# A change to a kernel

A Trainium2 kernel in raw Bass for eight cores. Each change is traced through the code before it is run; then its result is given, and at the end why.

## The inputs

From the reference program:

~~~python
kernel_name = 'mk_macaron_d1_jaxref_1024_383fa0'
~~~

The reference program's inputs, by name, type and shape, before any split over the cores:

~~~text
L0_attn_tokens: float32 [8, 2048, 1024]
L0_attn_Wq: float32 [1024, 1024]
L0_attn_bq: float32 [1024]
L0_attn_Wk: float32 [1024, 1024]
L0_attn_bk: float32 [1024]
L0_attn_Wv: float32 [1024, 1024]
L0_attn_bv: float32 [1024]
L0_attn_Wo: float32 [1024, 1024]
L0_attn_bo: float32 [1024]
L0_attn_dist_scale: float32 []
L0_attn_W1: float32 [1024, 4096]
L0_attn_b1: float32 [4096]
L0_attn_W2: float32 [4096, 1024]
L0_attn_b2: float32 [1024]
L0_attn_ln1_g: float32 [1024]
L0_attn_ln1_b: float32 [1024]
L0_attn_ln2_g: float32 [1024]
L0_attn_ln2_b: float32 [1024]
L0_ffn_Ws1: float32 [1024, 512]
L0_ffn_Ws2: float32 [512, 1024]
L0_ffn_W1: float32 [8, 1024, 512]
L0_ffn_W2: float32 [8, 512, 1024]
L0_ffn_Wr: float32 [1024, 8]
~~~

## The kernel

This version passes the check below. Parts that the changes do not touch are left out, as marked.

~~~python
import contextlib
import itertools
import numpy as np
import concourse.bass as bass
import concourse.mybir as mybir
from concourse.bass_utils import run_bass_kernel_spmd
F32 = mybir.dt.float32
BF16 = mybir.dt.bfloat16
I32 = mybir.dt.int32
AF = mybir.ActivationFunctionType
ALU = mybir.AluOpType
AX = mybir.AxisListType
T = 2048
D = 1024
NDC = 8
# ... lines 16 to 27 left out
def as8(a):
    return a.rearrange("p (c f) -> p c f", c=8)
class Once:
    def __init__(self, eng, before=None):
        self.eng = eng
        self.met = dict(before or {})
    def wait_ge(self, sem, v):
        if v > 0 and self.met.get(sem.num, 0) < v:
            self.eng.wait_ge(sem, v)
            self.met[sem.num] = v
# ... lines 38 to 57 left out
        self.up, self.logit, self.relu, self.square, self.lt = (
            one("up"), one("logit"), one("relu"), one("square"), one("lt"))
# ... lines 60 to 69 left out
        self.d_y = many("d_y", 4)
        self.d_tr = many("d_tr", 2)
        self.d_xt = many("d_xt", 4)
        self.d_xn3 = one("d_xn3")
        self.d_out = many("d_out", 4)
        self.sc, self.exp, self.pm, self.pv = one("sc"), one("exp"), one("pm"), one("pv")
        self.den, self.rec, self.at = one("den"), one("rec"), one("at")
        self.fill, self.half = one("fill"), one("half")
# ... lines 78 to 80 left out
        self.xn3, self.sq3 = one("xn3"), one("sq3")
# ... lines 82 to 86 left out
        self.w1, self.w2, self.x, self.st = many("w1", "w2", "x", "st")
        self.up, self.relu, self.hs, self.down, self.acc, self.sum = many("up", "relu", "hs", "down", "acc", "sum")
# ... lines 89 to 92 left out
class Kern:
    def __init__(self, nc, es):
        self.nc = nc
        def din(name, shape, dtype=F32):
            return nc.dram_tensor(name, shape, dtype, kind="ExternalInput").ap()
        def dint(name, shape, dtype):
            return nc.dram_tensor(name, shape, dtype, kind="Internal").ap()
# ... lines 100 to 117 left out
        self.out_d = nc.dram_tensor("out", [T, D], F32, kind="ExternalOutput").ap()
        self.wcS1 = dint("wcS1", [128, 4096], BF16)
        self.wcS2 = dint("wcS2", [128, 4096], BF16)
        self.wcWo = dint("wcWo", [2, 128, 4096], BF16)
        self.wcW1 = dint("wcW1", [8, 128, 4096], BF16)
# ... lines 123 to 128 stand in the diff
        self.KT = sb("KT", [128, 8 * T], BF16)
        self.VV = sb("VV", [128, VCOLS], BF16)
        self.QP = sb("QP", [128, 8 * 1024], BF16)
# ... lines 132 to 134 left out
        self.HT = sb("HT", [128, 8 * 512], BF16)
        self.HT3 = self.HT[:, :].rearrange("p (c t) -> p c t", c=8)
        self.H1 = sb("H1", [128, 16 * 512], BF16)
        self.Y = sb("Y", [128, 4 * D], F32)
        self.XT = sb("XT", [128, D], F32)
        self.SG = sb("SG", [128, 2 * D], BF16)
# ... lines 141 to 144 left out
        self.wr = sb("wr", [128, 72], BF16)
# ... lines 146 to 187 left out
    def bank(self, i):
        return self.PS[:, 512 * i:512 * (i + 1)]
# ... lines 190 to 207 left out
    def ytile(self, tt):
        return self.Y[:, D * tt:D * tt + D]
# ... lines 210 to 216 left out
        lo, step = vbase(j), 256 if j == 0 else 192
        return self.VV[:, lo:lo + 8 * step].rearrange("p (q c) -> p q c", c=step)[:, :, 64:step - 64]
    def v_dst(self, j, hh):
        lo, step = vbase(j), 256 if j == 0 else 192
# ... lines 221 to 225 left out
        o = 256 * (h // 2) + 128 * (h % 2)
        return self.VV[0:h, o:o + 128]
    def q_of(self, p):
# ... lines 229 to 234 stand in the diff
    def __init__(self):
        self.stat = {}
# ... lines 237 to 266 left out
class Op:
    def __init__(self, name, on, behind, rank, late):
        self.name = name
        self.on = on
        self.behind = behind
        self.rank = rank
        self.late = late
        self.missing = 0
        self.seq = 0
        self.ready = 0.0
# ... lines 277 to 282 stand in the diff
        self.heirs = {}
        self.fills = []
        self.fill_share = []
        self.bank_of = {}
# ... lines 287 to 294 left out
    def op(self, name, on, behind, rank=2, late=0.0):
        o = Op(name, dict(on), list(behind), rank, late)
        o.seq = len(self.ops)
        self.ops[name] = o
        return o
    def attention(self):
        for n in range(512):
            tb, p, uc = n // 128, (n // 16) % 8, n % 16
            g = n // 16
            if n % 2 == 0:
                behind = [("exp", n - 1)] if n else []
# ... lines 306 to 309 left out
            behind = [("scores", n - n % 2)] + ([("pv", n - 4)] if n > 3 else [])
            self.op(("exp", n), {"ACT": 1.018}, behind, 3)
            self.op(("mul", n), {"DVE": 0.69}, [("exp", n)], 3)
            behind = [("mul", n)] + ([("norm", g - 1)] if uc == 0 and g else [])
            self.op(("pv", n), {"PE": 0.431}, behind)
            if uc == 15:
                self.op(("rec", g), {"ACT": 1.93}, [("pv", n)] + ([("norm", g - 1)] if g else []), 0)
                behind = [("rec", g)] + ([("wo_row", tb - 1, 3, 1)] if p == 0 and tb else [])
                self.op(("norm", g), {"DVE": 1.41}, behind, 0)
            if tb and uc == 0:
                behind = [("scores", 16 * (g - 3) - 2), ("q_store", tb, p)]
                self.op(("q_load", g), {"SP": 0.7}, behind + ([("q_load", g - 1)] if g > 8 else []), 1, late=2.5)
    def product(self, key, mms, behind, outs, share):
        for i, (name, length, more) in enumerate(mms):
            self.fills.append((name, length, list(more) + (list(behind) if i == 0 else []), i == 0, i == len(mms) - 1,
                               key))
        for name, on, more, rank in outs:
            self.op(name, on, [mms[-1][0]] + list(more), rank)
        self.freed_by[key] = outs[-1][0]
        self.fill_share.append((len(self.fills), share))
    def products(self):
        MM = 0.2165
        either = lambda a, d: {"ACT": a, "DVE": d}
        xn2 = []
        def proj(which, p, tq):
            behind = []
            if which == "q" and p >= 4:
                behind = [("load", ("Wq1",))]
            mms = [(("proj", which, p, tq, dc), MM, ()) for dc in range(NDC)]
            if which == "k":
                outs = [(("k_out", p, tq), either(0.69, 0.75), (), 1)]
            elif tq == 0:
                more = [("scores", 16 * (p - 3) - 2)] if p >= 4 else []
                outs = [(("q_out", p, tq), either(0.69, 0.75), more, 1)]
            else:
                k = len(self.q_order) % 4
                more = [("q_store",) + self.q_order[-4]] if len(self.q_order) >= 4 else []
# ... lines 347 to 366 left out
        for dh in range(2):
            mms = [(("row", dh, p), MM, ()) for p in range(8)]
            self.product(("row", dh), mms, [("load", ("wo", 0, dh))], [(("row_out", dh), {"DVE": 0.69},
                                                                        [("row_load",)], 1)], 0)
        for j in range(3):
            self.op(("split", j), {"DVE": 0.69 if j == 2 else 1.95}, [("split", j - 1)] if j else [("row_out", 1)], 3)
            self.op(("bo", j), {"SP": 0.6}, [("split", j)] + ([("bo", j - 1)] if j else []), 3, late=3.0)
        for q in later[14:]:
            proj("q", *q)
        self.y_after = xn2[-1]
        for p in range(4, 8):
# ... lines 378 to 389 stand in the diff
                    order = [(fg, fc, lo, 256) for lo in (0, 256) for fg in (0, 1, 2) for fc in range(4)] + order[12:]
# ... lines 391 to 396 stand in the diff
                order = [(dh, tt) for dh in range(2) for tt in range(4)]
                if fh == 1:
                    order = [(dh, tt) for tt in range(4) for dh in range(2)]
                for dh, tt in order:
                    mms = []
                    for g in range(16):
                        more = [("load", ("w2", b, dh, 2 * fh + g // 8))] if g % 8 == 0 else []
                        more += self.up_outs(b, fh, g)
# ... lines 405 to 434 stand in the diff
    @staticmethod
    def up_outs(b, fh, g):
        fg, fc = 4 * fh + g // 4, g % 4
        return [("up_out", b, fg, fc, lo) for lo in ((0, 256) if fg < 3 else (0,))]
    @staticmethod
    def dn_last(b, fh):
        return ("dn", b, fh, 1, 3, 15)
    def rows(self, b):
# ... lines 443 to 449 stand in the diff
                self.op(("stat_a", what, b, tt), dv(0.69), [first], 2)
                self.op(("stat_b", what, b, tt), dv(0.99), [("stat_a", what, b, tt)], 0)
        for tt in range(4):
            self.op(("l1_center", b, tt), dv(1.28), [("stat_b", "l1", b, tt), ("load", ("ga", b))], 2)
            self.op(("rs", "l1", b, tt), sg(0.49), [("stat_b", "l1", b, tt)], 0)
            more = [("l1_out", b, tt - 1)] if tt else []
# ... lines 456 to 469 stand in the diff
            self.op(("z", b, tt), dv(1.28), [("rs", "l2", b, tt), ("l2_center", b, tt), ("xb", b, tt)], 2)
            self.op(("l3_neg", b, tt), dv(0.15), [("stat_b", "l3", b, tt)], 2)
# ... lines 472 to 487 stand in the diff
        for fh in range(2):
            order += [("w1", fg) for fg in range(4 * fh, 4 * fh + 4)]
            order += [("w2", dh, fq) for dh in range(2) for fq in (2 * fh, 2 * fh + 1)]
        return order + [("s1",), ("s2",)]
    def used_up(self, name):
        kind = name[0]
        if kind == "Wq1":
            return self.proj_end
# ... lines 496 to 499 left out
        if kind == "w1":
            fg = name[2]
# ... lines 502 to 505 left out
        if kind == "s1":
            lo, hi = self.moe_parts(name[1])[-1]
            return ("s1", name[1], lo, hi, 3, 7)
        lo, hi = self.moe_parts(name[1])[-1]
        return ("s2", name[1], lo, 3, 1, 3)
    def loads(self):
# ... lines 512 to 514 left out
        for i, name in enumerate(order):
            if i < 2:
                behind = []
            elif i == 2:
                behind = [("proj", "k", 3, 3, 7)]
            elif i == 3:
                behind = [("proj", "q", 3, 3, 7)]
            else:
# ... lines 523 to 529 stand in the diff
    def run(self):
        end, waits = {}, {}
        pe = {}
        for name, length, behind, first, final, key in self.fills:
            pe[name] = self.op(name, {"PE": length}, behind)
        for o in self.ops.values():
            o.missing = len(set(o.behind))
            for x in set(o.behind):
# ... lines 538 to 543 left out
        stream = self.fills
        banks = {6: 0.0, 7: 0.0}
        self.bank_by = {6: None, 7: None}
        state = {"f": 0, "s": 0, "v": 0, "bank": None, "wide": False, "open": False}
# ... lines 548 to 556 stand in the diff
                return 1e9
            return total[tb] + (total[tb + 1] - total[tb] - ahead) * u / 64.0 + (head if tb == 0 else 0) * (1 - u / 64.0)
        def done(o, t):
            end[o.name] = t
            for h in self.heirs.get(o.name, ()):
# ... lines 562 to 569 left out
        def start(o, e, t):
# ... lines 571 to 573 left out
            length = o.on[e]
# ... lines 575 to 584 left out
        def tensor():
# ... lines 586 to 594 left out
            if state["f"] < len(stream):
                name, length, behind, first, final, key = stream[state["f"]]
                o = pe[name]
                if not o.missing:
                    t = max(o.ready, free["PE"])
                    if first:
                        known = [(max(x, 0.0), k) for k, x in banks.items() if x is not None]
                        if known:
                            x, k = min(known)
                            state["bank"] = k
# ... lines 605 to 608 left out
                return None
            t = min(c[0] for c in cand)
            now = {c[1]: c[2] for c in cand if c[0] <= t + 1e-9}
# ... lines 612 to 618 stand in the diff
                if not o.on:
                    done(o, o.ready + o.late)
                elif "PE" not in o.on:
                    for e in o.on:
                        waiting[e].append(o)
        keys = {x[0]: x for x in stream}
        outs = {v: k for k, v in self.freed_by.items()}
        while True:
# ... lines 627 to 662 left out
            else:
                name, length, behind, first, final, key = keys[o.name]
# ... lines 665 to 685 left out
        self.no = {}
        self.out = {}
        self.grp = {}
# ... lines 689 to 692 left out
        for name, length, behind, first, final, key in self.fills:
# ... lines 694 to 751 left out
def tensor_first(K, F, S, te, w):
    def v_half(j, hh):
# ... lines 754 to 762 left out
        for dc in range(NDC):
            m = te.matmul(K.bank(6 + hh), K.xnT2(dc, 128 * j, 128), wt[:, dc, :], start=dc == 0, stop=dc == 7,
                          skip_group_check=True)
        m.then_inc(S.v_mm, 1)
    wr = as8(K.wr[:, 0:64])
    for k in range(16 + VAL):
# ... lines 769 to 799 left out
        if on(DOWN):
# ... lines 801 to 804 left out
            for dh in range(2):
                w.wait_ge(S.add, 2 * i + dh - 2)
                for fc in range(4):
                    m = te.matmul(K.bank(3 + (2 * i + dh) % 3), K.hs1(b, fc)[:, 128 * tt:128 * tt + 128],
                                  K.ws2[:, fc, 512 * dh:512 * dh + 512], start=fc == 0, stop=fc == 3,
                                  skip_group_check=True)
# ... lines 811 to 813 left out
        if k - VAL == 14:
# ... lines 815 to 817 left out
            te.matmul(K.bank(2)[0:1, 0:1], K.fm[:, 0:1], K.ones[:, 0:1], start=True, stop=True,
                      skip_group_check=True).then_inc(S.rflag, 1)
def tensor_general(K, S, G, te, w, again):
# ... lines 821 to 826 left out
    for tb in range(4):
        for ex in range(NE):
# ... lines 829 to 838 left out
            for tt in range(4):
                for dh in range(2):
                    w.wait_ge(G.acc, d - 3)
                    for fc in range(4):
                        m = te.matmul(K.bank(4 + d % 4), h[:, 512 * fc + 128 * tt:512 * fc + 128 * tt + 128],
                                      w2[:, fc, 512 * dh:512 * dh + 512], start=fc == 0, stop=fc == 3,
                                      skip_group_check=True)
# ... lines 846 to 869 left out
def tensor_main(K, F, P, S, te, w):
    wr = as8(K.wr[:, 0:64])
    for st in P.steps:
        kind = st[0]
        if kind == "scores":
            first = st[1]
            tb, p, uc = first // 128, (first // 16) % 8, first % 16
# ... lines 877 to 953 left out
        elif kind == "wo_row":
# ... lines 955 to 958 left out
            te.matmul(K.bank(P.bank_of[("wo", b, tt, dh)]), K.sel[:, 128 * dh:128 * dh + 128], K.bo6[:, :],
                      start=False, stop=True, skip_group_check=True).then_inc(S.fill, 1)
        elif kind == "up":
            b, fg, fc, lo, nn, dc = st[1:]
# ... lines 963 to 971 left out
            m = te.matmul(K.bank(P.bank_of[key])[:, 0:nn], as8(K.slot(kk))[:, dc, 128 * fc:128 * fc + 128],
                          K.HT[:, 512 * dc + lo:512 * dc + lo + nn], start=dc == 0, stop=dc == 7,
                          skip_group_check=True)
            if dc == 7:
                m.then_inc(S.fill, 1)
        elif kind == "dn":
# ... lines 978 to 989 left out
            if g == 15:
                m.then_inc(S.fill, 1)
            elif g == 7 and tt == 3:
                m.then_inc(S.half, 1)
        elif kind == "s1":
            b, lo, hi, fc, dc = st[1:]
            key = ("s1", b, lo, fc)
            kk, v = P.load_at[("s1", b)]
            if dc == 0:
                w.wait_ge(S.d_ring[kk % 4], v)
                bank_ready(S, P, w, key)
                for tt in range(hi):
                    s, v = P.tr_at[("l3", b, tt)]
# ... lines 1003 to 1009 stand in the diff
            b, lo, hi, tt, dc = st[1:]
            key = ("lg", b, lo)
# ... lines 1012 to 1018 stand in the diff
        elif kind == "s2":
            b, lo, tt, dh, fc = st[1:]
            key = ("s2", b, tt, dh)
            kk, v = P.load_at[("s2", b)]
# ... lines 1023 to 1025 left out
            hi = dict(P.moe_parts(b))[lo]
            w.wait_ge(S.sq3, P.no[("sq3", b, lo, hi, fc)])
# ... lines 1028 to 1030 left out
            if fc == 3:
                m.then_inc(S.fill, 1)
        elif kind == "flag_mm":
# ... lines 1034 to 1036 left out
            te.matmul(K.bank(P.bank_of[("flag",)])[0:1, 0:1], K.fm[:, 1:2], K.ones[:, 0:1], start=True, stop=True,
                      skip_group_check=True).then_inc(S.fill, 1)
# ... lines 1039 to 1142 left out
def vector_general(K, S, G, ve, w, again):
# ... lines 1144 to 1147 left out
    for tb in range(4):
# ... lines 1149 to 1167 left out
        for tt in range(4):
# ... lines 1169 to 1171 left out
            ve.scalar_tensor_tensor(tmp, accs[:, D * tt:D * tt + D], 0.5, tmp, ALU.mult, ALU.add).then_inc(G.sum, 1)
# ... lines 1173 to 1190 left out
    w.wait_ge(S.d_sp[6], 32)
    if p >= 4:
        w.wait_ge(S.sc, 16 * (p - 3))
# ... lines 1194 to 1199 stand in the diff
    for st in P.steps:
        kind = st[0]
        if P.where[st] != "DVE":
            continue
        if kind == "mul":
            n = st[1]
            tb, uc = n // 128, n % 16
# ... lines 1207 to 1212 left out
        elif kind == "norm":
# ... lines 1214 to 1216 left out
            if p == 0 and g:
                w.wait_ge(S.fill, P.grp[("wo", g // 8 - 1, 3, 1)])
# ... lines 1219 to 1222 left out
        elif kind == "k_out":
            p, tq = st[1:]
            key = ("k", p, tq)
            w.wait_ge(S.fill, P.grp[key])
# ... lines 1227 to 1230 left out
        elif kind == "q_out":
            p, tq = st[1:]
            key = ("q", p, tq)
            w.wait_ge(S.fill, P.grp[key])
# ... lines 1235 to 1238 left out
            else:
                dst = K.SG[:, q_stage_free(F, P, S, w, p, tq)]
            ve.tensor_scalar(dst, K.bank(P.bank_of[key]), 0.125, K.bqc[:, p:p + 1], ALU.mult, ALU.add
                             ).then_inc(copied, 1)
        elif kind == "up_out":
            b, fg, fc, lo = st[1:]
            key = ("up", b, fg, fc, lo)
            g = 4 * fg + fc
# ... lines 1247 to 1252 stand in the diff
            dh = st[1]
            xh = K.XT[0:1, 512 * dh:512 * dh + 512]
            w.wait_ge(S.fill, P.grp[("row", dh)])
            w.wait_ge(S.d_rowc, 32)
            ve.tensor_add(xh, K.bank(P.bank_of[("row", dh)])[0:1, :], xh).then_inc(copied, 1)
        elif kind == "split":
            j = st[1]
            f = K.XT[0:1, :]
            hi = K.XT[32 * j + 32:32 * j + 33, 0:512].bitcast(BF16)
            w.wait_ge(copied, P.out[("row_out", 1)][1])
            w.wait_ge(S.split, 2 * j)
            ve.tensor_copy(hi, f).then_inc(S.split, 1)
            if j < 2:
                w.wait_ge(S.split, 2 * j + 1)
                ve.tensor_sub(f, f, hi).then_inc(S.split, 1)
                w.wait_ge(S.split, 2 * j + 2)
        elif kind == "wo_out":
            b, tt, dh = st[1:]
            i = 4 * b + tt
# ... lines 1272 to 1278 stand in the diff
            b, fh, dh, tt = st[1:]
            key = ("dn", b, fh, dh, tt)
            yh = K.ytile(tt)[:, 512 * dh:512 * dh + 512]
            w.wait_ge(S.fill, P.grp[key])
            w.wait_ge(S.fin, P.no[("l1_fin", b, tt)])
            if fh:
                w.wait_ge(copied, P.out[("dn_out", b, 0, dh, tt)][1])
            ve.tensor_add(yh, K.bank(P.bank_of[key]), yh).then_inc(copied, 1)
        elif kind == "sq3":
            b, lo, hi, fc = st[1:]
            hf = K.H1[:, 512 * fc + 128 * lo:512 * fc + 128 * hi]
            w.wait_ge(S.copied["ACT"], P.out[("s1_out", b, lo, hi, fc)][1])
            ve.tensor_mul(hf, hf, hf).then_inc(S.sq3, 1)
        elif kind == "lg_out":
            b, lo, hi = st[1:]
            key = ("lg", b, lo)
            w.wait_ge(S.fill, P.grp[key])
            ve.tensor_copy(K.LT[:, 32 * b + 8 * lo:32 * b + 8 * hi], K.bank(P.bank_of[key])[:, 8 * lo:8 * hi]
                           ).then_inc(copied, 1)
# ... lines 1298 to 1304 stand in the diff
            what, b, tt = st[1:]
            if what == "l1":
                w.wait_ge(copied, P.out[("wo_out", b, tt, 0)][1])
                w.wait_ge(copied, P.out[("wo_out", b, tt, 1)][1])
# ... lines 1309 to 1311 left out
            else:
                w.wait_ge(S.z, P.no[("z", b, tt)])
# ... lines 1314 to 1317 left out
        elif kind == "l1_center":
            b, tt = st[1:]
            kk, v = P.load_at[("ga", b)]
            ga = K.slot(kk).bitcast(F32)
# ... lines 1322 to 1326 left out
        elif kind == "l1_out":
            b, tt = st[1:]
            ga = K.slot(P.load_at[("ga", b)][0]).bitcast(F32)
# ... lines 1330 to 1337 left out
            ve.scalar_tensor_tensor(K.SG[:, D * k:D * k + D], K.ytile(tt), K.small(P.small_no[("l1", b, tt)])[2],
                                    ga[:, D:2 * D], ALU.mult, ALU.add).then_inc(S.x1n, 1)
        elif kind == "l1_fin":
            b, tt = st[1:]
            w.wait_ge(S.x1n, P.no[("l1_out", b, tt)])
# ... lines 1343 to 1345 left out
        elif kind == "xb":
# ... lines 1347 to 1349 left out
            ve.tensor_add(K.xt(b, tt), K.xt(b, tt), gc[:, D:2 * D]).then_inc(S.xb, 1)
# ... lines 1351 to 1357 left out
        elif kind == "z":
# ... lines 1359 to 1361 left out
            w.wait_ge(S.xb, P.no[("xb", b, tt)])
# ... lines 1363 to 1400 left out
        sc.activation(K.stag[s], K.xs[i], AF.Identity, bias=nm or c[3], scale=rs or c[2]).then_inc(S.apply, 1)
# ... lines 1402 to 1406 left out
        sc.activation(K.v_dst(j, hh), K.v_src(hh), AF.Identity, bias=0.0, scale=1.0).then_inc(S.v_out, 1)
# ... lines 1408 to 1432 left out
def scalar_general(K, S, G, sc, w, again):
# ... lines 1434 to 1436 left out
    for tb in range(4):
# ... lines 1438 to 1443 left out
        if again:
            for tt in range(4):
# ... lines 1446 to 1456 left out
                sc.activation(K.SG[:, 0:D], tmp, AF.Identity, bias=nm, scale=rs).then_inc(G.xn, 1)
# ... lines 1458 to 1463 left out
def scalar_main(K, F, P, S, sc, w):
    copied = S.copied["ACT"]
    for st in P.steps:
        kind = st[0]
# ... lines 1468 to 1488 left out
        elif kind == "k_out":
            p, tq = st[1:]
            key = ("k", p, tq)
            w.wait_ge(S.fill, P.grp[key])
# ... lines 1493 to 1496 left out
        elif kind == "q_out":
            p, tq = st[1:]
            key = ("q", p, tq)
            w.wait_ge(S.fill, P.grp[key])
# ... lines 1501 to 1504 left out
            else:
                dst = K.SG[:, q_stage_free(F, P, S, w, p, tq)]
            sc.activation(dst, K.bank(P.bank_of[key]), AF.Identity, bias=K.bqc[:, p:p + 1], scale=0.125
                          ).then_inc(copied, 1)
        elif kind == "up_out":
            b, fg, fc, lo = st[1:]
            key = ("up", b, fg, fc, lo)
            g = 4 * fg + fc
# ... lines 1513 to 1518 stand in the diff
            b, lo, hi, fc = st[1:]
            key = ("s1", b, lo, fc)
            w.wait_ge(S.fill, P.grp[key])
            sc.activation(K.H1[:, 512 * fc + 128 * lo:512 * fc + 128 * hi],
                          K.bank(P.bank_of[key])[:, 0:128 * (hi - lo)], AF.Relu).then_inc(copied, 1)
# ... lines 1524 to 1529 left out
        elif kind == "l3_out":
# ... lines 1531 to 1534 left out
            w.wait_ge(S.neg, 32 + P.no[("l3_neg", b, tt)])
# ... lines 1536 to 1538 left out
            w.wait_ge(S.nm, 32 + P.no[st])
            w.wait_ge(S.d_tr[s], P.tr_before[("l3", b, tt)])
            sc.activation(K.SG[:, D * s:D * s + D], K.ytile(tt), AF.Identity, bias=c[3], scale=c[2]
                          ).then_inc(S.xn3, 1)
# ... lines 1543 to 1545 left out
def sync_first(K, F, S, sp, w):
    for i in range(4):
        sp.dma_start(K.xs[i], K.x0_d[128 * i:128 * i + 128, :]).then_inc(S.d_x[i], 16)
    sp.dma_start(K.ac, K.ds_d.broadcast_to([128, 1])).then_inc(S.d_cols, 16)
    sp.dma_start(K.cols, K.cols_d).then_inc(S.d_cols, 16)
    for i in range(4, 16):
        sp.dma_start(K.xs[i], K.x0_d[128 * i:128 * i + 128, :]).then_inc(S.d_x[i], 16)
    for j in range(8):
        sp.dma_start(K.wide[:, 496 * j:496 * j + 496], K.widea_d[:, 496 * j:496 * j + 496]).then_inc(S.d_wide, 16)
    sp.dma_start(K.XT[0:1, :], K.rows_d[1:2, :]).then_inc(S.d_ra, 16)
    sp.dma_start(K.GC[0:1, 0:D], K.rows_d[3:4, :]).then_inc(S.d_ra, 16)
    for k in range(16 + VAL):
        if 0 <= k - ROW2 < 16:
# ... lines 1559 to 1562 left out
            sp.dma_start(K.x1_d[128 * i:128 * i + 128, :], K.xs[i]).then_inc(S.d_sp[i % 8], 16)
        if 0 <= k - ROW2 - 1 < 16:
# ... lines 1565 to 1570 left out
            sp.dma_start_transpose(K.xnT2tile(i), K.stag[s]).then_inc(S.d_t2[s], 16)
        if k == 16:
            w.wait_ge(S.row, 1)
            sp.dma_start(K.rowc_d, K.XT[0:1, :]).then_inc(S.d_rowc, 16)
            sp.dma_start(K.GC.rearrange("p (r d) -> p r d", r=2),
                         K.rows_d[4:6, :].unsqueeze(0).broadcast_to([128, 2, D])).then_inc(S.d_gc, 16)
# ... lines 1577 to 1597 left out
def piece_free(P, S, w, name):
# ... lines 1599 to 1610 left out
    if old[0] == "ga":
        for tt in range(4):
            w.wait_ge(S.x1n, P.no[("l1_out", old[1], tt)])
    elif old[0] == "w2" and old[3] % 2 == 0:
        w.wait_ge(S.half, P.half[end])
    else:
        w.wait_ge(S.fill, P.grp[P.group_of[end]])
def sync_main(K, F, P, S, sp, w):
    copy_no = {name: i for i, name in enumerate(P.copies())}
    for st in P.steps:
        kind = st[0]
        if P.where[st] != "SP":
            continue
        if kind == "q_load":
            g = st[1]
            tb, p = g // 8, g % 8
            w.wait_ge(S.sc, 16 * (g - 3))
            w.wait_ge(S.d_qs[P.q_slot[(tb, p)]], P.qs_at[(tb, p)])
            w.wait_ge(S.d_ql, 16 * (g - 8))
            sp.dma_start(K.q_of(p), K.q_d[tb, p]).then_inc(S.d_ql, 16)
        elif kind == "q_store":
# ... lines 1632 to 1636 left out
            sp.dma_start(K.q_d[tq, p], K.SG[:, 512 * k:512 * k + 512]).then_inc(S.d_qs[k], 16)
        elif kind == "issue":
# ... lines 1639 to 1642 left out
            if name[0] == "ga":
                sp.dma_start(K.slot(k).bitcast(F32).rearrange("p (r d) -> p r d", r=2),
                             K.rows_d[0:2, :].unsqueeze(0).broadcast_to([128, 2, D])).then_inc(S.d_ring[k % 4], 16)
            else:
# ... lines 1647 to 1649 left out
                sp.dma_start(K.slot(k), src[name[2:]] if len(name) > 2 else src).then_inc(S.d_ring[k % 4], 16)
        elif kind == "row_load":
            w.wait_ge(S.d_rowc, 16)
            sp.dma_start(K.XT[0:1, :], K.rows_d[2:3, :]).then_inc(S.d_rowc, 16)
        elif kind == "bo":
            j = st[1]
            hi = K.XT[32 * j + 32:32 * j + 33, 0:512].bitcast(BF16)
            w.wait_ge(S.split, 2 * j + 1)
            for dh in range(2):
                w.wait_ge(S.d_bo[dh], 16 * j)
                sp.dma_start(K.bo6[3 * dh + j:3 * dh + j + 1, :], hi[:, 512 * dh:512 * dh + 512]
                             ).then_inc(S.d_bo[dh], 16)
        elif kind == "x1":
            b, tt = st[1:]
            i = 4 * b + tt
# ... lines 1665 to 1673 stand in the diff
            k, v = P.tr_at[("l1", b, tt)]
            w.wait_ge(S.x1n, P.no[("l1_out", b, tt)])
# ... lines 1676 to 1683 stand in the diff
        elif kind == "x1_again":
            b, tt = st[1:]
            i = 4 * b + tt
            if b == 3:
                w.wait_ge(S.sc, 512)
# ... lines 1689 to 1709 stand in the diff
            for tt in range(4):
# ... lines 1711 to 1724 stand in the diff
    po.dma_start(K.ws1, K.Ws1_d.rearrange("(c p) f -> p c f", p=128)).then_inc(S.d_ws1, 16)
    w.wait_ge(S.d_x[3], 16)
    po.dma_start(K.ws2, K.Ws2_d.rearrange("(c p) f -> p c f", p=128)).then_inc(S.d_ws2, 16)
    po.dma_start(K.sel[:, :], K.sel_d).then_inc(S.d_sel, 16)
    w.wait_ge(S.d_x[7], 16)
    for k in range(2):
        po.dma_start(as8(K.slot(k)), piece(K.Wv_d, 0, k)).then_inc(S.d_wv, 16)
    for k in range(16 + VAL):
        j = k - VAL
        if 0 <= j < 16:
# ... lines 1735 to 1737 left out
            if j >= 10:
                w.wait_ge(S.up, 16)
# ... lines 1740 to 1748 left out
        if k == ROW2 + 12:
# ... lines 1750 to 1752 left out
            po.dma_start(as8(K.slot(2)), piece(K.Wk_d, 0, 0)).then_inc(S.d_wk0, 16)
        if k == ROW2 + 16:
# ... lines 1755 to 1759 left out
            po.dma_start(as8(K.slot(3)), piece(K.Wq_d, 0, 0)).then_inc(S.d_wq0, 16)
# ... lines 1761 to 1763 left out
            po.dma_start(as8(K.HT[:, :]), piece(K.Wk_d, 0, 1)).then_inc(S.d_wk1, 16)
def pool_general(K, S, G, po, w, again):
    w1 = K.VV[:, 0:4096].rearrange("p (c f) -> p c f", c=8)
    w2 = K.VV[:, 4096:8192].rearrange("p (c f) -> p c f", c=4)
    for n in range(4 * NE):
        ex = n % NE
        w.wait_ge(G.up, 4 * n)
# ... lines 1771 to 1788 left out
def pool_main(K, F, P, S, po, w):
# ... lines 1790 to 1793 left out
    po.dma_start(as8(K.slot(4)), piece(K.Wq_d, 0, 1)).then_inc(S.d_wq1, 16)
# ... lines 1795 to 1825 left out
def settled_main(P, S, w):
    for k in range(2):
        w.wait_ge(S.d_wc[k], 16 * ((len(P.copies()) - k + 1) // 2))
        w.wait_ge(S.d_bo[k], 48)
        w.wait_ge(S.d_tr[k], P.tr_cnt[k])
# ... lines 1831 to 1839 stand in the diff
    w.wait_ge(S.d_xn3, 64)
def settled_engines(P, S, w):
    w.wait_ge(S.rt, 32)
    w.wait_ge(S.fill, P.ng)
    w.wait_ge(S.copied["DVE"], P.copies_of["DVE"])
# ... lines 1845 to 1858 left out
def whole(K, F, P, S, eng, first, general, main):
# ... lines 1860 to 1869 left out
    w.wait_ge(S.copied["DVE"], P.out[("flag_out",)][1])
# ... lines 1871 to 1882 left out
        K = Kern(nc, es)
        S = Sems(nc, es)
        F = First()
        P = Plan()
# ... lines 1887 to 1940 left out
~~~

## The check

Each version is built for the chip and then run in the instruction-level simulator with its race detector on. The run must end, and the outputs must be finite and agree with the reference within bounds. A version can fail by a data race, a semaphore race, a deadlock, NaN or inf, wrong values, a read of memory that it has not written, or a refusal by the build. The simulator fills memory that was never written with NaN and refuses most reads of bytes that still belong to an earlier tile.

## Change 1, to the kernel above

~~~diff
--- before.py
+++ after.py
@@ -123,6 +123,7 @@
         self.wcW2 = dint("wcW2", [2, 4, 128, 4096], BF16)
         self.x1_d = dint("x1sp", [T, D], F32)
         self.q_d = dint("qsp", [4, 8, 128, 512], BF16)
+        self.z_d = dint("zsp", [T, D], F32)
         self.xn3_d = dint("xn3sp", [128, NDC * T], BF16)
         self.rowc_d = dint("rowc", [1, D], F32)
         sb = lambda name, shape, dtype: es.enter_context(nc.sbuf_tensor(name, shape, dtype))
@@ -229,6 +230,12 @@
         return self.QP[:, 512 * (p % 4):512 * (p % 4) + 512]
     def eb(self, n):
         return self.EB[:, 1024 * (n % 4):1024 * (n % 4) + 1024]
+    def xn3t(self, b):
+        return self.HT[:, :] if b == 3 else self.H1[:, 4096:8192]
+    def zt(self, b, tt):
+        if b == 3:
+            return self.ytile(tt)
+        return self.H1[:, 2048:4096].bitcast(F32) if tt % 2 else self.XT[:, :]
     def xt(self, b, tt):
         return self.KT[:, 2 * D * tt:2 * D * tt + 2 * D].bitcast(F32) if b == 3 else self.XT[:, :]
 class First:
@@ -277,6 +284,8 @@
 class Plan:
     FLY = 0.12
     COPIED = 235.0
+    LIGHT = 0.5
+    WO = ((0, 0), (1, 0), (0, 1), (1, 1), (2, 0), (3, 0), (2, 1), (3, 1))
     OVER = 0.09
     def __init__(self):
         self.ops = {}
@@ -378,12 +387,13 @@
             proj("q", p, 1)
         self.proj_end = xn2[-1]
         for b in range(4):
-            for tt in range(4):
-                for dh in range(2):
-                    mms = [(("wo", b, tt, dh, p), MM, ()) for p in range(8)]
-                    mms += [(("wo_row", b, tt, dh), MM, [("bo", 2)])]
-                    self.product(("wo", b, tt, dh), mms, [("norm", 8 * b + 7), ("load", ("wo", b, dh))],
-                                 [(("wo_out", b, tt, dh), {"DVE": 0.74}, [("x1", b, tt)], 1)], b + 1)
+            for tt, dh in self.WO:
+                mms = [(("wo", b, tt, dh, p), MM, ()) for p in range(8)]
+                mms += [(("wo_row", b, tt, dh), MM, [("bo", 2)])]
+                self.product(("wo", b, tt, dh), mms, [("norm", 8 * b + 7), ("load", ("wo", b, dh))],
+                             [(("wo_out", b, tt, dh), {"DVE": 0.74}, [("x1", b, tt)], 1)], b + 1)
+            if b:
+                self.experts(b - 1, b + 1)
             for fh in range(2):
                 order = [(fg, fc, 0, 512) for fg in range(4 * fh, 4 * fh + 4) for fc in range(4)]
                 if fh == 0:
@@ -391,6 +401,10 @@
                 for fg, fc, lo, nn in order:
                     behind = [("load", ("w1", b, fg))] + [("l1_tr", b, tt) for tt in range((lo + nn) // 128)]
                     more = [self.dn_last(b, 0)] if fh else [self.proj_end] if b == 0 else []
+                    if b and fg == 1:
+                        more += [("out", b - 1, 1), ("out", b - 1, 3)]
+                    elif b and fg in (2, 3):
+                        more += [("xn3_store", b - 1)]
                     mms = [(("up", b, fg, fc, lo, nn, dc), MM * nn / 512 + 0.012 * (nn < 512), ()) for dc in range(NDC)]
                     on = either(0.69, 0.75) if nn == 512 else either(0.473, 0.45)
                     self.product(("up", b, fg, fc, lo), mms, behind, [(("up_out", b, fg, fc, lo), on, more, 1)], b + 1)
@@ -405,30 +419,34 @@
                         mms.append((("dn", b, fh, dh, tt, g), MM, more))
                     self.product(("dn", b, fh, dh, tt), mms, [], [(("dn_out", b, fh, dh, tt), {"DVE": 0.69},
                                                                    [("l1_fin", b, tt)], 1)], b + 1)
-            for lo, hi in self.moe_parts(b):
-                for fc in range(4):
-                    nn = 128 * (hi - lo)
-                    length = MM * nn / 512 + 0.012
-                    mms = [(("s1", b, lo, hi, fc, dc), length, ()) for dc in range(NDC)]
-                    self.product(("s1", b, lo, fc), mms, [("load", ("s1", b))] + [("l3_tr", b, tt) for tt in range(hi)],
-                                 [(("s1_out", b, lo, hi, fc), {"ACT": 0.39 if nn > 128 else 0.27}, (), 1)], b + 1)
-                    self.op(("sq3", b, lo, hi, fc), {"DVE": 0.29 if nn > 128 else 0.23}, [("s1_out", b, lo, hi, fc)], 1)
-                mms = [(("lg", b, lo, hi, tt, dc), 0.045, ()) for tt in range(lo, hi) for dc in range(NDC)]
-                self.product(("lg", b, lo), mms, [], [(("lg_out", b, lo, hi), {"DVE": 0.16}, (), 1)], b + 1)
-                for tt in range(lo, hi):
-                    for dh in range(2):
-                        mms = [(("s2", b, lo, tt, dh, fc), MM, [("sq3", b, lo, hi, fc)]) for fc in range(4)]
-                        more = [("router_a",)] if 4 * b + tt == 15 else []
-                        self.product(("s2", b, tt, dh), mms, [("load", ("s2", b))],
-                                     [(("moe_out", b, tt, dh), {"DVE": 0.69}, more, 1)], b + 1)
-                    i = 4 * b + tt
-                    self.op(("out", b, tt), {"SP": 1.7}, [("moe_out", b, tt, 0), ("moe_out", b, tt, 1)], 2, late=2.0)
-            self.op(("xn3_store", b), {"SP": 3.5}, [("lg", b, *self.moe_parts(b)[-1], 3, 7)], 8, late=4.0)
+        self.experts(3, 4)
         self.op(("router_a",), {"DVE": 1.3}, [("lg_out", 3, 3, 4)], 0)
         self.op(("router_exp",), {"ACT": 0.2}, [("router_a",)], 0)
         self.op(("router_b",), {"DVE": 1.6}, [("router_exp",), ("moe_out", 3, 3, 1)], 2)
         self.product(("flag",), [(("flag_mm",), 0.1, [("router_b",)])], [], [(("flag_out",), {"DVE": 0.1}, (), 0)], 4)
         self.op(("router_c",), {"DVE": 1.0}, [("flag_out",)], 3)
+    def experts(self, b, share):
+        MM = 0.2165
+        for lo, hi in self.moe_parts(b):
+            for fc in range(4):
+                nn = 128 * (hi - lo)
+                length = MM * nn / 512 + 0.012
+                mms = [(("s1", b, lo, hi, fc, dc), length, ()) for dc in range(NDC)]
+                self.product(("s1", b, lo, fc), mms, [("load", ("s1", b))] + [("l3_tr", b, tt) for tt in range(hi)],
+                             [(("s1_out", b, lo, hi, fc), {"ACT": 0.39 if nn > 128 else 0.27}, (), 1)], share)
+                self.op(("sq3", b, lo, hi, fc), {"DVE": 0.29 if nn > 128 else 0.23}, [("s1_out", b, lo, hi, fc)], 1)
+            mms = [(("lg", b, lo, hi, tt, dc), 0.045, ()) for tt in range(lo, hi) for dc in range(NDC)]
+            self.product(("lg", b, lo), mms, [], [(("lg_out", b, lo, hi), {"DVE": 0.16}, (), 1)], share)
+            for tt in range(lo, hi):
+                for dh in range(2):
+                    mms = [(("s2", b, lo, tt, dh, fc), MM, [("sq3", b, lo, hi, fc)]) for fc in range(4)]
+                    more = [("router_a",)] if 4 * b + tt == 15 else []
+                    more += [("z_load", b, tt)] if b < 3 else []
+                    self.product(("s2", b, tt, dh), mms, [("load", ("s2", b))],
+                                 [(("moe_out", b, tt, dh), {"DVE": 0.69}, more, 1)], share)
+                i = 4 * b + tt
+                self.op(("out", b, tt), {"SP": 1.7}, [("moe_out", b, tt, 0), ("moe_out", b, tt, 1)], 2, late=2.0)
+        self.op(("xn3_store", b), {"SP": 3.5}, [("l3_tr", b, 3)], 6, late=4.0)
     @staticmethod
     def moe_parts(b):
         return ((0, 2), (2, 4)) if b < 3 else ((0, 2), (2, 3), (3, 4))
@@ -443,7 +461,7 @@
         sg = lambda t: {"ACT": t}
         dv = lambda t: {"DVE": t}
         for tt in range(4):
-            behind = [self.y_after] if b == 0 else [("out", b - 1, tt)]
+            behind = [self.y_after] if b == 0 else [("z_store", b - 1, tt), ("l3_out", b - 1, tt)]
             self.op(("x1", b, tt), {"SP": 1.8}, behind + ([("x1", b, tt - 1)] if tt else []), 2, late=2.2)
         for tt in range(4):
             for what, first in (("l1", ("wo_out", b, tt, 1)), ("l2", ("dn_out", b, 1, 1, tt)), ("l3", ("z", b, tt))):
@@ -456,14 +474,14 @@
             more += [("l1_tr", b, tt - 2)] if tt > 1 else [("l3_tr", b - 1, tt + 2)] if b else [self.proj_end] + [
                 ("q_store",) + x for x in self.q_order[-4:]]
             self.op(("l1_out", b, tt), dv(1.28), [("rs", "l1", b, tt), ("l1_center", b, tt)] + more, 2)
-            more = [("lg", b - 1, 2, 4, 3, 7), ("xn3_store", b - 1)] if b else [self.proj_end]
+            more = [] if b else [self.proj_end]
             self.op(("l1_tr", b, tt), {"SP": 1.4}, [("l1_out", b, tt)] + more, 0, late=2.2)
             self.op(("l1_fin", b, tt), dv(1.28), [("l1_out", b, tt)], 15)
             if b == 3:
-                self.op(("x1_again", b, tt), {"SP": 1.8}, [("scores", 510)], 25, late=4.0)
+                self.op(("x1_again", b, tt), {"SP": 1.8}, [("scores", 510), ("x1_again", 2, 3)], 25, late=4.0)
             else:
-                more = [("z", b, tt - 1)] if tt else [("z", b - 1, 3)] if b else [("bo", 2)]
-                self.op(("x1_again", b, tt), {"SP": 1.8}, more, 10, late=4.0)
+                more = [("z", b, tt - 1)] if tt else [("out", b - 1, 2)] if b else [("bo", 2)]
+                self.op(("x1_again", b, tt), {"SP": 1.8}, more, 1, late=4.0)
             self.op(("xb", b, tt), dv(1.22), [("x1_again", b, tt)], 6)
             self.op(("l2_center", b, tt), dv(1.28), [("stat_b", "l2", b, tt)], 2)
             self.op(("rs", "l2", b, tt), sg(0.49), [("stat_b", "l2", b, tt)], 0)
@@ -472,16 +490,22 @@
             more = [("l3_out", b, tt - 1)] if tt else []
             more += [("l3_tr", b, tt - 2)] if tt > 1 else [("l1_tr", b, tt + 2)]
             self.op(("l3_out", b, tt), sg(2.26), [("l3_neg", b, tt)] + more, 2)
-            self.op(("l3_tr", b, tt), {"SP": 1.3}, [("l3_out", b, tt), ("up", b, 7, 3, 0, 512, 7)], 0, late=2.2)
+            self.op(("l3_tr", b, tt), {"SP": 1.3}, [("l3_out", b, tt), self.dn_last(b, 1) if b < 3 else ("up", b, 7, 3, 0, 512, 7)],
+                    0, late=2.2)
+            if b < 3:
+                self.op(("z_store", b, tt), {"SP": 1.7}, [("z", b, tt)], 1, late=2.0)
+                more = [("z", b, 3)] if tt == 0 else [self.dn_last(b, 1)] if tt == 1 else [("out", b, tt - 2)]
+                self.op(("z_load", b, tt), {"SP": 1.8}, [("z_store", b, tt)] + more, 3, late=2.2)
     def chunks(self):
         out = [("Wq1",)]
         for tb in range(4):
             out += [("wo", tb, 0), ("wo", tb, 1), ("ga", tb)]
+            if tb:
+                out += [("s1", tb - 1), ("s2", tb - 1)]
             for fh in range(2):
                 out += [("w1", tb, fg) for fg in range(4 * fh, 4 * fh + 4)]
                 out += [("w2", tb, dh, fq) for dh in range(2) for fq in (2 * fh, 2 * fh + 1)]
-            out += [("s1", tb), ("s2", tb)]
-        return out
+        return out + [("s1", 3), ("s2", 3)]
     @staticmethod
     def copies():
         order = [("wo", 0), ("wo", 1)]
@@ -523,7 +547,8 @@
                 behind = [self.used_up(order[i - 4])]
             if i > 1:
                 behind.append(("issue", order[i - 1]))
-            o = self.op(("issue", name), {"POOL" if name[0] == "Wq1" else "SP": 3.2}, behind, 8)
+            o = self.op(("issue", name), {"POOL" if name[0] == "Wq1" else "SP": 3.2}, behind,
+                        {"wo": 1, "ga": 3, "s1": 5, "s2": 5}.get(name[0], 8))
             self.op(("load", name), {}, [("issue", name)], late=2.3)
             if name[0] in ("wo", "w1", "w2", "s1", "s2"):
                 o.ready = 11.0 * (copies[name[0:1] + name[2:]] + 1) + 20.0
@@ -548,9 +573,11 @@
         self.freed = {}
         pend = {}
         total = [0] * 6
+        light = ("wo", "wo_row", "s1", "lg", "s2")
+        weight = list(itertools.accumulate((self.LIGHT if x[0][0] in light else 1.0 for x in stream), initial=0.0))
         for k, (upto, share) in enumerate(self.fill_share):
-            total[share + 1] = upto
-        head, ahead = 40, 60
+            total[share + 1] = weight[upto]
+        head, ahead = 0, 60
         def due(pairs):
             tb, u = divmod(pairs, 64)
             if tb >= 4:
@@ -612,7 +639,7 @@
             if 0 in now:
                 return t, now[0]
             if 1 in now and 2 in now:
-                return t, now[1] if due(state["s"] // 2) <= state["f"] else now[2]
+                return t, now[1] if due(state["s"] // 2) <= weight[state["f"]] else now[2]
             return t, now.get(1) or now[2]
         for o in list(self.ops.values()):
             if not o.missing:
@@ -1003,7 +1030,7 @@
                     w.wait_ge(S.d_tr[s], v)
             c, nn = 512 * dc + 128 * lo, 128 * (hi - lo)
             m = te.matmul(K.bank(P.bank_of[key])[:, 0:nn], as8(K.slot(kk))[:, dc, 128 * fc:128 * fc + 128],
-                          K.HT[:, c:c + nn], start=dc == 0, stop=dc == 7, skip_group_check=True)
+                          K.xn3t(b)[:, c:c + nn], start=dc == 0, stop=dc == 7, skip_group_check=True)
             if dc == 7:
                 m.then_inc(S.fill, 1)
         elif kind == "lg":
@@ -1012,7 +1039,7 @@
             if tt == lo and dc == 0:
                 bank_ready(S, P, w, key)
             c = 512 * dc + 128 * tt
-            m = te.matmul(K.bank(P.bank_of[key])[:, 8 * tt:8 * tt + 8], K.HT[:, c:c + 128], wr[:, dc, :],
+            m = te.matmul(K.bank(P.bank_of[key])[:, 8 * tt:8 * tt + 8], K.xn3t(b)[:, c:c + 128], wr[:, dc, :],
                           start=dc == 0, stop=dc == 7, skip_group_check=True)
             if tt == hi - 1 and dc == 7:
                 m.then_inc(S.fill, 1)
@@ -1194,6 +1221,12 @@
 def k_place_free(S, w):
     w.wait_ge(S.d_cols, 32)
     w.wait_ge(S.down, 32)
+def inner_free(S, w, b, fg):
+    if b and fg == 1:
+        w.wait_ge(S.d_out[1], 32 * b)
+        w.wait_ge(S.d_out[3], 32 * b)
+    elif b and fg in (2, 3):
+        w.wait_ge(S.d_xn3, 16 * b)
 def vector_main(K, F, P, S, ve, w):
     gb, gc = K.GB, K.GC
     copied = S.copied["DVE"]
@@ -1247,6 +1280,7 @@
             nn = 512 if fg >= 3 else 256
             o = 512 * (g % 16) + lo
             w.wait_ge(S.fill, P.grp[key])
+            inner_free(S, w, b, fg)
             ve.tensor_scalar(K.H1[:, o:o + nn], K.bank(P.bank_of[key])[:, 0:nn], K.b1c[:, g:g + 1], 0.0, ALU.add,
                              ALU.max).then_inc(copied, 1)
         elif kind == "row_out":
@@ -1272,7 +1306,7 @@
             key = ("wo", b, tt, dh)
             yh = K.ytile(tt)[:, 512 * dh:512 * dh + 512]
             w.wait_ge(S.fill, P.grp[key])
-            w.wait_ge(S.d_y[tt], 16 * (b + 1))
+            w.wait_ge(S.d_y[tt], 32 * b + 16)
             ve.scalar_tensor_tensor(yh, yh, K.rs2[:, i:i + 1], K.bank(P.bank_of[key]), ALU.mult, ALU.add
                                     ).then_inc(copied, 1)
         elif kind == "dn_out":
@@ -1298,7 +1332,9 @@
         elif kind == "moe_out":
             b, tt, dh = st[1:]
             key = ("s2", b, tt, dh)
-            yh = K.ytile(tt)[:, 512 * dh:512 * dh + 512]
+            yh = K.zt(b, tt)[:, 512 * dh:512 * dh + 512]
+            if b < 3:
+                w.wait_ge(S.d_out[tt], 32 * b + 16)
             w.wait_ge(S.fill, P.grp[key])
             ve.scalar_tensor_tensor(yh, K.bank(P.bank_of[key]), 0.5, yh, ALU.mult, ALU.add).then_inc(copied, 1)
         elif kind == "stat_a":
@@ -1513,6 +1549,7 @@
             nn = 512 if fg >= 3 else 256
             o = 512 * (g % 16) + lo
             w.wait_ge(S.fill, P.grp[key])
+            inner_free(S, w, b, fg)
             sc.activation(K.H1[:, o:o + nn], K.bank(P.bank_of[key])[:, 0:nn], AF.Relu, bias=K.b1c[:, g:g + 1],
                           scale=1.0).then_inc(copied, 1)
         elif kind == "s1_out":
@@ -1665,9 +1702,9 @@
             if b == 0:
                 w.wait_ge(S.fill, P.grp[("q", 7, 3)])
             else:
-                w.wait_ge(S.d_out[tt], 16 * b)
+                w.wait_ge(S.xn3, P.no[("l3_out", b - 1, tt)])
             w.wait_ge(S.d_sp[i % 8], 16 * (i // 8 + 1))
-            w.wait_ge(S.d_y[tt], 16 * b)
+            w.wait_ge(S.d_y[tt], 32 * b)
             sp.dma_start(K.ytile(tt), K.x1_d[128 * i:128 * i + 128, :]).then_inc(S.d_y[tt], 16)
         elif kind == "l1_tr":
             b, tt = st[1:]
@@ -1676,8 +1713,7 @@
             if b == 0:
                 w.wait_ge(S.fill, P.grp[("q", 7, 1)])
             else:
-                w.wait_ge(S.fill, P.grp[("lg", b - 1, 2)])
-                w.wait_ge(S.d_xn3, 16 * b)
+                w.wait_ge(S.fill, P.grp[("up", b - 1, 7, 3, 0)])
             w.wait_ge(S.d_tr[k], v - 16)
             sp.dma_start_transpose(K.HT3[:, :, 128 * tt:128 * tt + 128], K.SG[:, D * k:D * k + D]
                                    ).then_inc(S.d_tr[k], 16)
@@ -1689,21 +1725,41 @@
             elif i == 0:
                 w.wait_ge(S.d_bo[0], 48)
                 w.wait_ge(S.d_bo[1], 48)
+            elif tt == 0:
+                w.wait_ge(S.d_out[2], 32 * b)
             else:
-                w.wait_ge(S.z, P.no[("z", (i - 1) // 4, (i - 1) % 4)])
+                w.wait_ge(S.z, P.no[("z", b, tt - 1)])
             k = tt if b == 3 else 0
             if b < 3:
                 w.wait_ge(S.d_xt[0], 16 * i)
             elif tt == 0:
                 w.wait_ge(S.d_xt[0], 192)
             sp.dma_start(K.xt(b, tt), K.x1_d[128 * i:128 * i + 128, :]).then_inc(S.d_xt[k], 16)
+        elif kind == "z_store":
+            b, tt = st[1:]
+            i = 4 * b + tt
+            w.wait_ge(S.z, P.no[("z", b, tt)])
+            w.wait_ge(S.d_y[tt], 32 * b + 16)
+            sp.dma_start(K.z_d[128 * i:128 * i + 128, :], K.ytile(tt)).then_inc(S.d_y[tt], 16)
+        elif kind == "z_load":
+            b, tt = st[1:]
+            i = 4 * b + tt
+            w.wait_ge(S.d_y[tt], 32 * b + 32)
+            w.wait_ge(S.d_out[tt], 32 * b)
+            if tt == 0:
+                w.wait_ge(S.z, P.no[("z", b, 3)])
+            elif tt == 1:
+                w.wait_ge(S.fill, P.grp[("dn", b, 1, 1, 3)])
+            else:
+                w.wait_ge(S.d_out[tt - 2], 32 * b + 32)
+            sp.dma_start(K.zt(b, tt), K.z_d[128 * i:128 * i + 128, :]).then_inc(S.d_out[tt], 16)
         elif kind == "l3_tr":
             b, tt = st[1:]
             k, v = P.tr_at[("l3", b, tt)]
             w.wait_ge(S.xn3, P.no[("l3_out", b, tt)])
-            w.wait_ge(S.fill, P.grp[("up", b, 7, 3, 0)])
+            w.wait_ge(S.fill, P.grp[("dn", b, 1, 1, 3) if b < 3 else ("up", b, 7, 3, 0)])
             w.wait_ge(S.d_tr[k], v - 16)
-            sp.dma_start_transpose(K.HT3[:, :, 128 * tt:128 * tt + 128], K.SG[:, D * k:D * k + D]
+            sp.dma_start_transpose(as8(K.xn3t(b))[:, :, 128 * tt:128 * tt + 128], K.SG[:, D * k:D * k + D]
                                    ).then_inc(S.d_tr[k], 16)
         elif kind == "xn3_store":
             b = st[1]
@@ -1711,14 +1767,14 @@
                 k, v = P.tr_at[("l3", b, tt)]
                 w.wait_ge(S.d_tr[k], v)
             w.wait_ge(S.d_xn3, 16 * b)
-            sp.dma_start(as8(K.xn3_d)[:, :, 512 * b:512 * b + 512], K.HT3).then_inc(S.d_xn3, 16)
+            sp.dma_start(as8(K.xn3_d)[:, :, 512 * b:512 * b + 512], as8(K.xn3t(b))).then_inc(S.d_xn3, 16)
         elif kind == "out":
             b, tt = st[1:]
             i = 4 * b + tt
             for dh in range(2):
                 w.wait_ge(S.copied["DVE"], P.out[("moe_out", b, tt, dh)][1])
-            w.wait_ge(S.d_out[tt], 16 * b)
-            sp.dma_start(K.out_d[128 * i:128 * i + 128, :], K.ytile(tt)).then_inc(S.d_out[tt], 16)
+            w.wait_ge(S.d_out[tt], 32 * b + 16 if b < 3 else 96)
+            sp.dma_start(K.out_d[128 * i:128 * i + 128, :], K.zt(b, tt)).then_inc(S.d_out[tt], 16)
 def pool_first(K, F, S, po, w):
     po.dma_start(K.id[:, :], K.ident_d).then_inc(S.d_id, 16)
     po.dma_start(K.wr[:, 0:64], K.Wr_d).then_inc(S.d_wr, 16)
@@ -1831,9 +1887,9 @@
     for k in range(4):
         w.wait_ge(S.d_ring[k], P.ring_cnt[k])
         w.wait_ge(S.d_qs[k], 16 * P.qs_loads(k))
-        w.wait_ge(S.d_y[k], 64)
+        w.wait_ge(S.d_y[k], 112)
         w.wait_ge(S.d_xt[k], 208 if k == 0 else 16)
-        w.wait_ge(S.d_out[k], 64)
+        w.wait_ge(S.d_out[k], 112)
     w.wait_ge(S.d_ql, 16 * 24)
     w.wait_ge(S.d_wq1, 16)
     w.wait_ge(S.d_rowc, 32)
~~~

### Trace

1. Hunks in order.
 - New DRAM `z_d`; new views `xn3t` (HT for b==3, else H1 columns 4096–8191) and `zt` (Y for b==3; else H1 2048–4095 for odd tt, XT for even tt).
 - Plan: constants `LIGHT` and `WO`; wo products in a new order; experts(b-1) moved between wo(b) and up(b). `up_out` for fg 1, 2, 3 gains dependencies. The x1, l1_tr, x1_again, l3_tr, xn3_store and new z_store/z_load dependencies change. Ring chunk order, ranks and weights change.
 - Tensor: s1 and lg read `xn3t`.
 - Vector/Scalar: `inner_free` before `up_out`; d_y wait 32b+16; `moe_out` on `zt` with a d_out wait.
 - SP: new waits for x1, l1_tr, x1_again, z_store, z_load, l3_tr, out. Finals become 112 for d_y and d_out.

2. Counts of `S.d_y[tt]`. x1(0) goes 0→16. z_store(0) waits 16 and goes to 32. x1(1) waits `32 * b` = 32, goes to 48, and wo_out(1) waits 32+16 = 48. z_store(2) ends at 96; x1(3) waits 96 and ends at 112, with no z_store for b=3. The settled value is 112. Each issue waits for the full previous value, so no two increments are in flight together; the full-16 warning of the Trainium skill's DMA page is respected.

3. Counts of `S.d_out[tt]`. z_load(0) waits 0, adds 16; moe_out waits 16; out waits 16 and reaches 32. Middle, b=2: z_load waits 64, reaches 80, moe_out waits 80, out reaches 96. Last, b=3: no load, out waits 96 and reaches 112. These agree with the final constant.

4. Is Y overwritten too early? x1(b,tt) writes `ytile(tt)`. Old contents are read by l3_out(b-1) on ScalarE and by z_store(b-1). The new waits are `S.xn3` at l3_out's number and d_y at 32b, which is z_store landed. stat_a and z precede l3_out. The removed d_out wait guarded the old out from Y, which for b<3 now reads `zt`. Y is free at that point.

5. XT for b<3 holds x1_again tiles, then even z tiles. z_load(b,0) waits for z(b,3), the last reader of the x1_again tile. z_load(b,2) waits `d_out[0]` ≥ 32b+32, which is out(b,0) landed. x1_again(1,0) waits `d_out[2]` ≥ 32, so out(0,2) is done and, through z_load(0,2), out(0,0) too. x1_again(b,1..3) wait for the preceding z. x1_again(3) goes to KT behind `S.sc` 512. d_xt[0] still totals 13 loads, 208.

6. H1 2048–4095, the columns of g%16 = 4..7. z_load(b,1) waits the fill of ("dn", b, 1, 1, 3). For fh==1 the order is tt outer, dh inner, so (3,1) is last, and matmuls complete in program order per the Trainium skill's TensorE page; all dn reads are over. z_load(b,3) waits out(b,1). The next writer, up_out(b+1, fg 1), waits d_out[1] and d_out[3] ≥ 32(b+1), both outs landed. Shape: 2048 bf16 bitcast to 1024 fp32, which equals D.

7. H1 4096–8191. l3_tr(b) waits the same dn fill. Readers are s1, lg and xn3_store. Next writer is up_out(b+1) with fg 2 or 3: its own fill wait places it after s1 and lg in PE order, and `d_xn3` ≥ 16(b+1) covers the store. Does fg 0 need a wait? It writes 0–2047, where s1_out and sq3 work and s2 reads; s2(b) is issued before up(b+1), and up_out waits the later fill. That closes it. fg 4–7 follow dn of the first half.

8. HT. l1_tr(b) loses the lg and d_xn3 waits. For b-1 < 3, lg and the store no longer touch HT; the remaining reader is up(b-1), whose last group ("up", b-1, 7, 3, 0) is awaited. At b=3 l3_tr writes HT after up(3,7,3,0), as `xn3t(3)` requires. The transpose destination for b<3 has the same [p, 8, 128] view; its column offset is 8192 bytes plus 256 per tt, multiples of 32.

9. DRAM `z_d`: z_store adds to d_y, and z_load waits 32b+32 before reading the same rows. The first read follows the write.

10. Could SP wait on something queued behind it? The queue follows the plan, so a plan ancestor makes a real wait safe. For tt=0, z(b,3) descends from x1_again(b,0), whose parent is out(b-1,2), which follows z_load(b-1,2) and out(b-1,0). For odd tt, dn_last(b,1) descends from up_out fg 1, whose parents are out(b-1,1) and out(b-1,3). For tt=2 the parent out(b,0) is enough. l1_tr's fill wait is covered because l1_out needs wo_out(b), after up(b-1) on PE.

11. A cycle through banks 6 and 7? moe_out(b,2) needs z_load(b,2), which needs out(b,0), which needs only moe_out of tt 0, earlier in the stream. z(b,3) needs dn(b) and x1_again(b), none of which waits on experts(b). x1_again(b,0) waits experts(b-1), which stand before up(b). No cycle appears.

12. Ring: wo0, wo1, ga, s1(b-1), s2(b-1), w1… follows PE use order. s2 takes wo0's slot, released by its last group; in `WO` tt=3 is still the last tile of each dh, and (3,1) stays last overall, which is what norm's wait on ("wo", …, 3, 1) needs. ga's slot goes to w1 fg 1 after the l1_out steps, and those do not depend on fg 1.

13. d_tr is shared by l1 and l3. Each transpose waits v-16, and l1_out(b,0) and (b,1) depend on l3_tr(b-1,2) and (b-1,3), keeping the per-slot order. All transposes issue from SP, one stream. The computation of `tr_at` is left out.

14. Overlap that is new: l1 statistics of b may run while the last l3 work of b-1 is pending. The slot rule behind `small_no` is in lines left out, so reuse of those small columns cannot be checked. z_store and z_load need no entry in `P.no` in the printed lines. `weight` has one entry more than the stream, so `weight[upto]` is within range.

15. No fault is found. The riskiest new access is z and normalised data parked inside H1 while up(b+1) refills it; `inner_free` with d_out ≥ 32b and d_xn3 ≥ 16b closes it. The remaining doubt is the unseen small-column reuse. The forecast is a pass.

Verdict before the run: it passes the check (chance of passing: 82 in 100).

### Result

The version passed the check.

## Why change 1 passed

A near version deadlocked:

~~~text
DeadlockException: Deadlock detected!
simulate(): machine quiescent with 5 timeline(s) still parked — deadlock:
  Core 0: SP waits for an instruction of its own.
  The program has branches, so an instruction said to be still to come may never run.
  Core 0: SP is stuck at I-858 (EventSemaphore, just before kernel.py:1736): d_xt0 (Sem194) is 160 and must be >= 192. SP I-859 (DMACopy, kernel.py:1736) would add 16, but comes 1 instruction after this wait, on the same engine; 2 more instructions would add to it.
[cut]
~~~

From that version to this one:

~~~diff
--- before.py
+++ after.py
@@ -479,8 +479,8 @@
             self.op(("l1_fin", b, tt), dv(1.28), [("l1_out", b, tt)], 15)
             if b == 3:
-                self.op(("x1_again", b, tt), {"SP": 1.8}, [("scores", 510)], 25, late=4.0)
+                self.op(("x1_again", b, tt), {"SP": 1.8}, [("scores", 510), ("x1_again", 2, 3)], 25, late=4.0)
             else:
                 more = [("z", b, tt - 1)] if tt else [("out", b - 1, 2)] if b else [("bo", 2)]
-                self.op(("x1_again", b, tt), {"SP": 1.8}, more, 10, late=4.0)
+                self.op(("x1_again", b, tt), {"SP": 1.8}, more, 1, late=4.0)
             self.op(("xb", b, tt), dv(1.22), [("x1_again", b, tt)], 6)
             self.op(("l2_center", b, tt), dv(1.28), [("stat_b", "l2", b, tt)], 2)
@@ -548,5 +548,6 @@
             if i > 1:
                 behind.append(("issue", order[i - 1]))
-            o = self.op(("issue", name), {"POOL" if name[0] == "Wq1" else "SP": 3.2}, behind, 8)
+            o = self.op(("issue", name), {"POOL" if name[0] == "Wq1" else "SP": 3.2}, behind,
+                        {"wo": 1, "ga": 3, "s1": 5, "s2": 5}.get(name[0], 8))
             self.op(("load", name), {}, [("issue", name)], late=2.3)
             if name[0] in ("wo", "w1", "w2", "s1", "s2"):
~~~

The near version broke on the order of SP's own queue. SP emits `x1_again` for `b == 3`, `tt == 0` with `w.wait_ge(S.d_xt[0], 192)`, and 192 is twelve loads of 16: all of blocks 0 to 2. In the near version that operation had only `("scores", 510)` as a plan parent, while `("x1_again", 2, 2)` and `(2, 3)` still needed `z`. The plan could therefore place the wait ahead of them.

Its message fits: `d_xt0` is 160, ten loads. I-859, directly after the wait, is the `b == 3`, `tt == 0` load itself: a wait for 192 stands before no other load, since for `b < 3` the value `16 * i` stops at 176. The two more instructions are the loads for `(2, 2)` and `(2, 3)`, queued later on SP, because ten of the thirteen loads on `d_xt[0]` have landed. 160 + 32 = 192, but SP cannot reach them.

The passing version adds `("x1_again", 2, 3)` as a parent for `b == 3`. Through `xb` and `z` within a block, and through `z_load` and `out` from one block to the next, the earlier loads precede that one, so all twelve are queued before the wait. The rank changes only shift preferences; the edge gives the guarantee. The rule, that an engine's wait must not need an increment queued behind it on that engine, comes from the message and from the code's single SP step list.

The refill of the H1 columns that hold z and the normalised data is closed separately, by `inner_free` and the `S.fill` wait before it.

The trace in hindsight. Step 10 asked the deciding question, whether SP could wait on something queued behind it, but tried it only on `z_load` and `l1_tr`. Step 5 counted "13 loads, 208" correctly and did not set the `192` wait against the plan parents of `x1_again` for `b == 3`. So the forecast held without closing the risk that the near version shows.



Step 14 rested on left-out lines for `small_no`, and step 13 for `tr_at`; the pass settles both doubts for the simulator only. Chip behaviour: not run.

To carry over. When a planner orders the instructions of one queue, give every semaphore wait on that queue whose order nothing else fixes a plan dependency on the last same-queue operation whose increment it needs, and check each such wait, including those the change only moves in priority.
